# A change to a kernel

A Trainium2 kernel in raw Bass. Each change is traced through the code before it is run; then its result is given, and at the end why.

## The inputs

The reference program's inputs, by name, type and shape:

~~~text
x: float32 [8, 512, 512]
ctx_768: float32 [8, 512, 384]
L0_xattn_Wv: float32 [256, 512]
L0_xattn_bv: float32 [256]
L0_xattn_Wt: float32 [256, 384]
L0_xattn_bt: float32 [256]
L0_ffn_w1: float32 [2048, 512]
L0_ffn_conv_w: float32 [2048, 1, 3]
L0_ffn_conv_b: float32 [2048]
L0_ffn_w2: float32 [512, 2048]
L1_xattn_w_q: float32 [512, 512]
L1_xattn_b_q: float32 [512]
L1_xattn_w_k: float32 [384, 512]
L1_xattn_b_k: float32 [512]
L1_xattn_w_v: float32 [384, 512]
L1_xattn_b_v: float32 [512]
L1_xattn_w_o: float32 [512, 512]
L1_xattn_b_o: float32 [512]
L1_ffn_W_r: float32 [512, 512]
L1_ffn_W_k: float32 [512, 512]
L1_ffn_W_v: float32 [512, 512]
L1_ffn_mu_r: float32 [512]
L1_ffn_mu_k: float32 [512]
~~~

## The kernel

This version passes the check below. Parts that the changes do not touch are left out, as marked.

~~~python
from contextlib import ExitStack
import numpy as np
import concourse.bass as bass
from concourse import mybir
F32 = mybir.dt.float32
F16 = mybir.dt.float16
BF16 = mybir.dt.bfloat16
ALU = mybir.AluOpType
ACT = mybir.ActivationFunctionType
AX = mybir.AxisListType
P = 128
B, S, D = 8, 512, 512
DC, H0, F = 384, 256, 2048
NH, DH = 16, 32
TT = S // P
KD, KC, KH, KF = D // P, DC // P, H0 // P, F // P
NG = 4
EPS_LN = 1e-5
EPS_DEN = 1e-8
ROUND = 1.5 * 2.0 ** 23
WS = 64.0
# ... lines 22 to 34 stand in the diff
            eng.nop(nofuse=True)
def starts():
    each = lambda names, value: {n: value for n in names.split()}
    norm = lambda batch: each("st mv z", 1 + batch * TT) | each("ve rstd", 1 + batch) | each("T", 1 + batch * KD)
    a = each("hi lo bias const ws wp wm wt raw0 raw1", 0) | norm(0) | each(
        "x cf zh zl ch cl proj pf sq ph pl norm root rec nmr dot w y add", 1)
    f = each("wd ws wt wq c tm", 0) | norm(0) | each("am r1 r2", 1) | each(
        "h y c1 g t c3 pk c2 aT am2 rs2 bc s2b u gq ga l2 res", 1) | each("nmr", 3) | each("zh zl", 1 + KD)
# ... lines 43 to 51 stand in the diff
        X = ctx.enter_context(nc.sbuf_tensor("X", [P, B * TT * D], F32))
        ident = ctx.enter_context(nc.sbuf_tensor("ident", [P, P], F32))
        ones = ctx.enter_context(nc.sbuf_tensor("ones", [P, P], F32))
        mhalf = ctx.enter_context(nc.sbuf_tensor("mhalf", [P, TT], F32))
        pairs = [ctx.enter_context(nc.psum_tensor(f"bank{i}", [P, 2, 512], F32)) for i in range(4)]
# ... lines 57 to 64 stand in the diff
                   wq=sm("wq", [P, 2 * KD * D], F16), wkv=sm("wkv", [P, 4 * KC * D], F16),
                   mu=sm("mu", [P, 2 * KD]), omu=sm("omu", [P, 2 * KD]))
        rows_of = lambda x, lo, hi: x[:, lo * S:hi * S].rearrange("p (c s) -> p c s", s=S)
        zz, cx = env["zz"], env["cx"]
        env.update(rows_of=rows_of, zh=rows_of(zz, 0, KD), zl=rows_of(zz, KD, 2 * KD),
                   cf=cx[:, 0:2 * KC * S].bitcast(F32).rearrange("p (c s) -> p c s", s=S),
                   ch=rows_of(cx, 2 * KC, 3 * KC), cl=rows_of(cx, 3 * KC, 4 * KC),
                   z=env["wkv"][:, 0:2 * TT * D].bitcast(F32).rearrange("p (q d) -> p q d", d=D))
        with ExitStack() as ffn:
            raw = [ffn.enter_context(nc.sbuf_tensor(n, [P, k], F32))
                   for n, k in (("w1raw", KD * F + 4 * KH * S), ("w2raw", KD * F))]
            fm = lambda n, shape, dt=F32: ffn.enter_context(nc.sbuf_tensor("f_" + n, shape, dt))
            env.update(w1q=raw[0][:, 0:KD * F // 2].bitcast(F16), cb=fm("cb", [P, KF]), cwm=fm("cwm", [P, 3 * KF]),
                       am=fm("am", [P, TT]), s1=fm("s1", [P, TT]), rs1=fm("rs1", [P, TT]),
                       wm=fm("wm", [P, 2]), wr=fm("wr", [P, 2]), nround=fm("nround", [P, 1]), round_c=fm("round", [P, 1]))
            f_sem = lambda n: sems["f"][n]
            f_tally = lambda n, per: Tally(f_sem(n), per)
            env.update(f=dict(st=fm("st", [P, TT, 6]), mv=fm("mv", [P, TT, 2]), ve=fm("ve", [P, TT]),
                              rstd=fm("rstd", [P, TT]), z=env["z"]),
                       f_am=f_tally("am", 3), f_r1=f_tally("r1", TT), f_r2=f_tally("r2", TT))
            f_tile = lambda b, q: tile(0 if isinstance(b, int) and b == B else b, q)
            env.update(f_norm=norm_tools(dict(env, tile=f_tile), env["f"], f_sem, f_tally, parts=True))
            cosine_attention(env, x_d, ctx_d, wv_d, bv_d, wt_d, bt_d, raw, w1_d, w2_d, cw_d, cb_d)
            ternary_ffn(env, raw, w2_d, ctx_d, wq_d, wk_d)
        softmax_attention(env, ctx_d, bq_d, bk_d, wvv_d, bvv_d, wo_d, bo_d, wr_d, wkk_d, mur_d, muk_d)
        channel_mix(env, wvo_d, out_d)
def credit(e, env, stage):
    for n, value in starts()[stage].items():
        if value:
            e.sem_inc(env["sems"][stage][n], value)
def norm_tools(env, a, sem, tally, load=None, parts=False):
    nc, X, tile = env["nc"], env["X"], env["tile"]
    st, mv, ve, rstd, z = a["st"], a["mv"], a["ve"], a["rstd"], a["z"]
    s_st, s_mv, s_ve, s_rstd, s_z, s_T = (tally(n, per) for n, per in
                                          (("st", TT), ("mv", TT), ("ve", 1), ("rstd", 1), ("z", TT), ("T", KD)))
    def stats(e, b, q):
        if load is not None and q == 0:
            load.wait(e, b, 1)
        e.bn_stats(st[:, q, :], tile(b, q)).then_inc(s_st.sem, 1)
    def moments(e, b):
        for q in range(TT):
            s_st.wait(e, b, q + 1)
            e.bn_aggr(mv[:, q, :], st[:, q, :]).then_inc(s_mv.sem, 1)
    def normalise(e, b, tiles=range(TT)):
        if 0 in tiles:
            s_rstd.wait(e, b, 1)
            s_T.wait(e, b, 0)
        for q in tiles:
            e.tensor_scalar(z[:, q, :], tile(b, q), mv[:, q, 0:1], rstd[:, q:q + 1],
                            ALU.subtract, ALU.mult).then_inc(s_z.sem, 1)
    def vector(e, b):
        for q in range(TT):
            stats(e, b, q)
        moments(e, b)
        normalise(e, b)
    def pool(e, b):
        s_mv.wait(e, b, TT)
        s_z.wait(e, b, 0)
        e.tensor_scalar(ve[:, :], mv[:, :, 1], EPS_LN, None, ALU.add).then_inc(s_ve.sem, 1)
        s_ve.wait(e, b, 1)
        e.tensor_tensor(rstd[:, :], ve[:, :], env["mhalf"][:, :], ALU.pow).then_inc(s_rstd.sem, 1)
    def chunk(e, b, c, bank, src=None):
        for q in range(TT):
            last = e.transpose(bank[:, q * P:(q + 1) * P], (src or z)[:, q, c * P:(c + 1) * P], env["ident"][:, :])
        last.then_inc(s_T.sem, 1)
    def tensor(e, b, T, free, ready=None, src=None):
        (ready or s_z).wait(e, b, TT)
        for c in range(KD):
            free.wait(e, b, max(c - 1, 0))
            chunk(e, b, c, T[c % 2], src)
    if parts:
        return stats, moments, normalise, pool, chunk, tensor, s_T, s_z, s_rstd
    return vector, pool, tensor, s_T, s_z
def load_split(items, s_raw, s_hi, s_lo):
    def sync(e, which=range(len(items))):
        for n in which:
            src, stage, hi, lo = items[n]
            e.dma_start(stage.rearrange("p (c n) -> p c n", n=src.shape[2]), src).then_inc(s_raw[n], 16)
    def scalar(e, which=range(len(items))):
        for n in which:
            src, stage, hi, lo = items[n]
            e.wait_ge(s_raw[n], 16)
            e.activation(hi, stage, ACT.Copy, scale=WS).then_inc(s_hi, 1)
    def vector(e, which=range(len(items))):
        for n in which:
            src, stage, hi, lo = items[n]
            e.wait_ge(s_hi, n + 1)
            e.scalar_tensor_tensor(lo, stage, WS, hi, ALU.mult, ALU.subtract).then_inc(s_lo, 1)
    return sync, scalar, vector
def batches(eng, first, last, body):
    with eng.Fori(first, last) as b:
        body(b)
def cosine_attention(env, x_d, ctx_d, wv_d, bv_d, wt_d, bt_d, raw, w1_d, w2_d, cw_d, cb_d):
    nc, X, tile, banks, ident, ones = (env[k] for k in ("nc", "X", "tile", "banks", "ident", "ones"))
    with ExitStack() as ctx:
        sb = lambda n, shape, dt=F32: ctx.enter_context(nc.sbuf_tensor("a_" + n, shape, dt))
        sem = lambda n: env["sems"]["a"][n]
        a = dict(st=sb("st", [P, TT, 6]), mv=sb("mv", [P, TT, 2]), ve=sb("ve", [P, TT]), rstd=sb("rstd", [P, TT]),
                 z=env["z"])
        zh, zl, cf, ch, cl = (env[k] for k in ("zh", "zl", "cf", "ch", "cl"))
        wvh, wvl = sb("wvh", [P, KD * H0], F16), sb("wvl", [P, KD * H0], F16)
        wth, wtl = sb("wth", [P, KC * H0], F16), sb("wtl", [P, KC * H0], F16)
        bias = sb("bias", [P, 2 * KH])
        stage = raw[0][:, KD * F:]
        pf, sq = (stage[:, k * 2 * KH * S:(k + 1) * 2 * KH * S].rearrange("p (m s) -> p m s", s=S) for k in range(2))
# ... lines 170 to 173 left out
        z, mv, rstd = a["z"], a["mv"], a["rstd"]
# ... lines 175 to 177 left out
        PARTS = (4, 8)
# ... lines 179 to 182 left out
        T, PB, NT, NV, DB = banks[0:2] + banks[6:8], banks[2:4], banks[4], banks[5], banks[6:8] + banks[2:4]
        tally = lambda n, per, by=1: Tally(sem(n), per, by)
        s_x, s_cf = tally("x", 1, 16), tally("cf", 1, 16)
        s_hi, s_lo, s_bias, s_const, s_ws = (sem(n) for n in ("hi", "lo", "bias", "const", "ws"))
        s_raw, LOADED = [sem(f"raw{i}") for i in range(2)], 32
# ... lines 188 to 196 left out
        stats, moments, normalise, ln_p, chunk, ln_t, s_T, s_z, s_rstd = norm_tools(env, a, sem, tally, s_x, parts=True)
        f_stats, f_moments, f_normalise, f_ln_p, f_chunk, _, f_T, f_z, f_rstd = \
# ... lines 199 to 208 left out
        def _(e):
# ... lines 210 to 228 left out
        def _(e):
# ... lines 230 to 233 left out
            e.affine_select(out=ident[:, :], in_=ident[:, :], compare_op=ALU.not_equal, fill=1.0,
                            base=0, pattern=[[-1, P]], channel_multiplier=1).then_inc(s_const, 1)
            e.memset(nround[:, :], -ROUND).then_inc(s_const, 1)
            e.memset(round_c[:, :], ROUND).then_inc(s_const, 1)
            def context(b):
                s_ch.wait(e, b, 1)
                e.tensor_tensor(cl[:, :, :], cf[:, :, :], ch[:, :, :], ALU.subtract).then_inc(s_cl.sem, 1)
            def split(b, i):
# ... lines 242 to 245 left out
                e.tensor_tensor(pl[:, m, :], pf[:, m, :], ph[:, m, :], ALU.subtract).then_inc(s_pl.sem, 1)
            def add(b):
                for q in range(TT):
                    s_y.wait(e, b, q + 1)
                    e.tensor_tensor(tile(b, q), tile(b, q), y[:, q % 2, :], ALU.add).then_inc(s_add.sem, 1)
            def centre(b):
                s_rstd.wait(e, b, 1)
                e.tensor_tensor(nmr[:, :], mv[:, :, 0], rstd[:, :], ALU.mult).then_inc(s_nmr.sem, 1)
                s_nmr.wait(e, b, 1)
                e.tensor_scalar(nmr[:, :], nmr[:, :], -1.0, None, ALU.mult).then_inc(s_nmr.sem, 1)
# ... lines 256 to 258 left out
            def step(b, last):
                split(b, 0)
                split(b, 1)
                if not last:
                    ln_p(e, b + 1)
                    centre(b + 1)
                split(b, 2)
                split(b, 3)
                if not last:
                    context(b + 1)
                if b == STATS_AT + 1:
                    f_ln_p(e, 0)
                add(b)
            steps(e, step)
        @block.scalar
        def _(e):
            def high(b, c):
                s_proj.wait(e, b, 0)
                s_T.wait(e, b, c + 1)
                e.activation(zh[:, c, :], T[c][:, :], ACT.Copy).then_inc(s_zh.sem, 1)
            def project(b, i):
# ... lines 280 to 290 left out
                e.activation(ph[:, m, :], pf[:, m, :], ACT.Copy).then_inc(s_ph.sem, 1)
            def normalised(b, q):
                s_nmr.wait(e, b, 2)
                s_T.wait(e, b, 0)
                e.activation(z[:, q, :], tile(b, q), ACT.Identity, bias=nmr[:, q:q + 1], scale=rstd[:, q:q + 1])\
                    .then_inc(s_z.sem, 1)
            def context(b):
                s_cf.wait(e, b, 1)
                s_proj.wait(e, b, KH - 2 * KH)
                e.activation(ch[:, :, :], cf[:, :, :], ACT.Copy).then_inc(s_ch.sem, 1)
# ... lines 301 to 323 left out
            def high_f(c):
                s_proj.wait(e, B, 0)
                f_T.wait(e, 0, c + 1)
                e.activation(zh[:, c, :], T[c][:, :], ACT.Copy).then_inc(s_zh.sem, 1)
# ... lines 328 to 331 left out
            def step(b, last):
                for i in range(2 * KH):
                    project(b, i)
                root_t(b)
                if not last:
                    context(b + 1)
                    normalised(b + 1, 0)
                    normalised(b + 1, 1)
                else:
                    for q in range(TT):
                        rescaled(q)
                root_v(b)
                if not last:
                    normalised(b + 1, 2)
                    normalised(b + 1, 3)
                    if b in QUANT:
                        settled(QUANT[b])
                    for c in range(KD):
                        high(b + 1, c)
                else:
                    for c in range(KD):
                        high_f(c)
            steps(e, step)
        @block.vector
        def _(e):
            def low(b, c):
                s_zh.wait(e, b, c + 1)
                e.tensor_tensor(zl[:, c, :], T[c][:, :], zh[:, c, :], ALU.subtract).then_inc(s_zl.sem, 1)
# ... lines 360 to 365 left out
            def total(i):
                e.wait_ge(s_ws, PARTS[0] if i == 0 else sum(PARTS) + 1)
                lo = i * PARTS[0]
                e.tensor_reduce(totals[:, i:i + 1], wsum[:, lo:lo + PARTS[i]], AX.X, ALU.add).then_inc(s_ws, 1)
            def weight_scale(i):
                e.wait_ge(s_wp, i + 1)
                e.tensor_scalar(wm[:, i:i + 1], NV[:, 8 + i:9 + i], 1.0 / (F * D), 1e-5, ALU.mult, ALU.max).then_inc(s_wm, 1)
# ... lines 373 to 378 left out
            def quantised(i):
                piece = raw[0][:, i * F:(i + 1) * F]
                e.wait_ge(s_ws, PARTS[0])
                e.tensor_scalar(piece, piece, wr[:, 0:1], 1.0, ALU.mult, ALU.min).then_inc(s_wt, 1)
                e.wait_ge(s_wt, 2 * i + 1)
                e.tensor_scalar(piece, piece, -1.0, ROUND, ALU.max, ALU.add).then_inc(s_wt, 1)
            def token_scales():
# ... lines 386 to 388 left out
                e.tensor_scalar(rs1[:, :], am[:, :], 1e-5, 1.0 / 127.0, ALU.max, ALU.mult).then_inc(s_am.sem, 1)
# ... lines 390 to 395 left out
            def low_f(c):
                s_zh.wait(e, B, c + 1)
                e.tensor_tensor(zl[:, c, :], T[c][:, :], zh[:, c, :], ALU.subtract).then_inc(s_zl.sem, 1)
# ... lines 399 to 412 left out
            def weigh(b, q):
# ... lines 414 to 416 left out
                e.tensor_tensor(y[:, q % 2, :], DB[q][:, :], w[:, q % 2, :], ALU.mult).then_inc(s_y.sem, 1)
# ... lines 418 to 425 left out
            def step(b, last):
                if not last:
                    tokens(b + 1)
                else:
                    s_T.wait(e, b, KD)
# ... lines 431 to 465 left out
        def _(e):
            e.wait_ge(s_const, 4)
            def project(b, i):
# ... lines 469 to 481 left out
                for c in range(k):
                    cols = slice(c * H0 + (m % KH) * P, c * H0 + (m % KH + 1) * P)
# ... lines 484 to 517 left out
            def transposed(b, c, prev=None):
                if c == 0:
                    if b == B:
                        s_r2.wait(e, 0, TT)
                    else:
                        s_z.wait(e, b, TT)
                if prev is not None and c < 2:
                    s_zl.wait(e, prev, c + 1)
                if prev is not None and c >= 2:
                    s_y.wait(e, prev, c - 1)
                (f_chunk if b == B else chunk)(e, 0 if b == B else b, c, T[c])
# ... lines 529 to 531 left out
            def step(b, last):
                for i in range(2 * KH):
                    project(b, i)
                    if b == 3 and i == 0:
                        total(0)
                norms_t(b)
                norms_v(b, (0, 1))
                dots(b, 0)
                norms_v(b, (2, 3))
                for q in range(1, TT):
                    dots(b, q)
                if last:
                    total(1)
                for c in range(KD):
                    transposed(b + 1, c, b)
            steps(e, step)
def ternary_ffn(env, raw, w2_d, ctx_d, wq_d, wk_d):
    nc, X, banks, ident, ones = (env[k] for k in ("nc", "X", "banks", "ident", "ones"))
    tile = lambda b, q: env["tile"](0 if isinstance(b, int) and b == B else b, q)
    with ExitStack() as ctx:
        sb = lambda n, shape, dt=F32: ctx.enter_context(nc.sbuf_tensor("f_" + n, shape, dt))
        sem = lambda n: env["sems"]["f"][n]
        tally = lambda n, per, by=1: Tally(sem(n), per, by)
        z, mv, rstd = (env["f"][k] for k in ("z", "mv", "rstd"))
# ... lines 556 to 574 left out
        part, top, s2b = slot32("cx", 2), slot32("cx", 6), slot32("cx", 7)
# ... lines 576 to 582 left out
        GROUPS = ((0, NG), (NG, 14), (14, KF))
# ... lines 584 to 602 left out
        stats, moments, normalise, ln_p, chunk, ln_t, s_T, s_z, s_rstd = env["f_norm"]
# ... lines 604 to 620 left out
        def slot(e, b, r):
            if r < NQ:
                s_l2.wait(e, b - 1, r + NQ + 1 if r + NQ + 1 < KF else s_l2.per)
# ... lines 624 to 635 left out
        def _(e):
# ... lines 637 to 645 left out
        def _(e):
# ... lines 647 to 663 left out
            def step(b, odd, has_a, has_c, ahead, ahead2, extra=False):
                for j in range(KF):
                    if has_c:
                        for r in in_step(lambda r: SCALED[r] - KF, j):
                            scaled(b - 2, odd, r)
                    if has_a:
                        for r in in_step(lambda r: SCALED[r], j):
                            scaled(b - 1, 1 - odd, r)
                    if ahead2 and j == 9:
                        ln_p(e, b + 2)
                        centre(b + 2)
                    if j not in DIRECT:
                        tap(b, odd, j)
# ... lines 677 to 682 left out
        def _(e):
            def high(b, odd, c, bank):
                s_h.wait(e, b - 1, 0)
                s_T.wait(e, b, c + 1)
                e.activation(zh(odd, c), bank[:, :], ACT.Copy).then_inc(s_zh.sem, 1)
# ... lines 688 to 730 left out
            def step(b, odd, has_a, has_c, ahead, ahead2, extra=False):
                for j in range(KF):
                    mine = []
                    if has_c:
                        mine += [(b - 2, odd, r) for r in in_step(lambda r: act_step(r) - KF, j) if on_act(r)]
                    if has_a:
                        mine += [(b - 1, 1 - odd, r) for r in in_step(act_step, j) if on_act(r)]
                    middle(b, odd, j)
                    if j not in DIRECT:
                        late(b, odd, j)
                    for m in mine:
                        whole(*m)
                    if j >= 2:
                        silu(b, odd, j - 2, has_c if j - 2 < NG else has_a)
                    elif has_a:
                        silu(b - 1, 1 - odd, KF - 2 + j, has_c)
                    if has_a and j == 7:
                        spread_out(b - 1)
                    if not has_a and j < TT:
                        normalised(1, j)
                    if not has_a and j in (4, 6, 8, 10):
                        settled(j // 2 - 2)
                    if has_a and not has_c and j == 1:
                        e.wait_ge(s_ws, 1)
                        e.activation(w2sum[:, :], AB[:, :], ACT.Copy).then_inc(s_wq, 1)
                    if ahead2 and j >= 12:
                        normalised(b + 2, j - 12)
                    late_by = 0 if has_a else 2
                    if ahead and j - late_by in (4, 5):
                        rescaled(b + 1, 2 * (j - late_by - 4))
                        rescaled(b + 1, 2 * (j - late_by - 4) + 1)
                    if ahead or extra:
                        for c in in_step(lambda c: (10, 11, 11, 12)[c] if c < KD else -1, j):
                            high(b + 1, 1 - odd, c, zbank(c))
# ... lines 765 to 784 left out
        def _(e):
# ... lines 786 to 803 left out
            def low(b, odd, c, bank):
                s_zh.wait(e, b, c + 1)
                e.tensor_tensor(zl(odd, c), bank[:, :], zh(odd, c), ALU.subtract).then_inc(s_zl.sem, 1)
# ... lines 807 to 821 left out
            def largest(b, odd, k):
                lo, hi = GROUPS[k]
# ... lines 824 to 915 left out
        def _(e):
            def linear1(b, odd, j):
# ... lines 918 to 920 left out
                for c in range(KD):
                    cols = slice(c * F + j * P, c * F + (j + 1) * P)
# ... lines 923 to 953 left out
            def transposed(b, c, has_c, extra):
                if c == 0:
                    (s_z if extra else s_r2).wait(e, b, TT)
                    s_s2b.wait(e, b - 1, 0)
                elif has_c:
                    s_res.wait(e, b - 3, c)
                chunk(e, b, c, zbank(c))
            def step(b, odd, has_a, has_c, ahead, ahead2, extra=False):
                for j in range(KF):
                    linear1(b, odd, j)
                    if has_c:
                        for r in in_step(lambda r: SECOND[r] - KF, j):
                            linear2(b - 2, r)
                    if has_a:
                        for r in in_step(lambda r: SECOND[r], j):
                            linear2(b - 1, r, ahead or extra)
                    if not has_a and j == 15:
                        e.wait_ge(s_wq, 1)
                        s_zl.wait(e, b + 1, 1)
                        for i in range(KF):
                            last = e.matmul(AB[:, :], ident16[:, :], w2q[:, i * D:(i + 1) * D],
                                            start=(i == 0), stop=(i == KF - 1))
                        last.then_inc(s_ws, 1)
                    if has_a and j == 4:
                        if not has_c:
                            e.wait_ge(s_wq, 2)
                        maxima(b - 1)
                    if has_a and j == 7:
                        spread(b - 1)
                    if ahead or extra:
                        for c in in_step(lambda c: (10, 11, 12, 12)[c] if c < KD else -1, j):
                            transposed(b + 1, c, has_c, extra)
# ... lines 986 to 997 left out
def softmax_attention(env, ctx_d, bq_d, bk_d, wv_d, bv_d, wo_d, bo_d, wr_d, wkk_d, mur_d, muk_d):
    nc, X, tile, banks, pairs, ident, ones = (env[k] for k in ("nc", "X", "tile", "banks", "pairs", "ident", "ones"))
# ... lines 1000 to 1015 left out
    with ExitStack() as ctx:
        sb = lambda n, shape, dt=F32: ctx.enter_context(nc.sbuf_tensor("s_" + n, shape, dt))
        sem = lambda n: env["sems"]["s"][n]
        tally = lambda n, per, by=1: Tally(sem(n), per, by)
        z = sb("z", [P, TT, D])
        a = dict(st=sb("st", [P, TT, 6]), mv=sb("mv", [P, TT, 2]), ve=sb("ve", [P, TT]), rstd=sb("rstd", [P, TT]),
                 z=z)
# ... lines 1023 to 1031 left out
        QA, KA = sb("QA", [P, NG, 4, S], F16), sb("KA", [P, NG, 4, S], F16)
# ... lines 1033 to 1037 left out
        zf = zz[:, :].bitcast(F32).rearrange("p (c s) -> p c s", s=S + 1)
        xh, xl = rows_of(cx, 0, 2 * KD), rows_of(cx, 2 * KD, 4 * KD)
        flat = lambda x: x.rearrange("p m h s -> p (m h s)").bitcast(F32)
        raw_k, raw_r = flat(QA[:, 0:2, :, :]), flat(QA[:, 2:4, :, :])
        part = [flat(KA[:, 0:1, :, :])[:, k * S:(k + 1) * S] for k in range(2)]
        xf = [flat(KA[:, 1:2, :, :])[:, k * S:(k + 1) * S] for k in range(2)] + [qkf[:, :]]
# ... lines 1044 to 1048 left out
        s_hi, s_lo, s_b, s_c = (sem(n) for n in ("hi", "lo", "b", "c"))
        s_raw = [sem(f"raw{i}") for i in range(4)]
# ... lines 1051 to 1063 left out
        s_part, s_xf, s_xh, s_xl = (tally(n, 2 * KD) for n in ("part", "xf", "xh", "xl"))
        norm_env = dict(env, tile=lambda b, q: tile(0 if isinstance(b, int) and b == B else b, q))
        stats, moments, normalise, ln_p, chunk, ln_t, s_T, s_z, s_rstd = norm_tools(norm_env, a, sem, tally, parts=True)
# ... lines 1067 to 1072 left out
        def steps(step, e, unrolled=False):
# ... lines 1074 to 1088 left out
        def stack(e, b, m, w):
# ... lines 1090 to 1094 left out
            high = qkh[m % 2]
            parts = ((high, high, qkl), (high, qkl, high))[w]
# ... lines 1097 to 1102 left out
        def _(e):
# ... lines 1104 to 1112 left out
            def step(b, m, first, last):
                proj, nxt, div, late = what(b, m, first, last)
                if m == 0 and not last:
                    context(b + 1)
                maximum_row(b, m)
                if nxt and not (first and m == 0):
                    stack(e, *nxt, 1)
                if proj:
                    stack(e, *proj, 0)
                if last and m == 2:
                    e.wait_ge(s_sc.sem, s_sc.count(b, 16 * 2))
                    e.wait_ge(s_raw[2], 32)
                    e.dma_start(raw_k.rearrange("p (c n) -> p c n", n=D), wkk_d.rearrange("(c p) n -> p c n", p=P))\
                        .then_inc(s_raw[2], 16)
# ... lines 1127 to 1143 left out
        def _(e):
            def context(b):
                s_ch.wait(e, b, KC)
                e.tensor_tensor(cl[:, :, :], cf[:, :, :], ch[:, :, :], ALU.subtract).then_inc(s_cl.sem, 1)
            def low(b, m, w):
                s_sh[(m - 1) % NG][w].wait(e, b, NSH if m else 0)
                s_qkh.wait(e, b, 2 * m + w + 1)
                e.tensor_tensor(qkl[:, w, :], qkf[:, :], qkh[m % 2][:, w, :], ALU.subtract).then_inc(s_qkl.sem, 1)
            def summed(b, m, p, i):
# ... lines 1153 to 1155 left out
                e.tensor_tensor(into, into, other, ALU.add).then_inc(s_sum.sem, 1)
            def divided(b, m):
                s_o.wait(e, b, 0)
                s_ah.wait(e, b, m + 1)
                e.tensor_tensor(atl[:, m, :], AT[:, m % 2, :], ath[:, m, :], ALU.subtract).then_inc(s_al.sem, 1)
            def mixed(i):
# ... lines 1162 to 1165 left out
                e.tensor_tensor(xl[:, i, :], xf[i % 3], xh[:, i, :], ALU.subtract).then_inc(s_xl.sem, 1)
            def step(b, m, first, last):
# ... lines 1168 to 1187 left out
                if last and m == 1:
                    s_p.wait(e, b, 2 * NG - 1)
                    e.memset(zf[:, :, 0:1], 0.0).then_inc(s_c, 1)
                    e.wait_ge(s_raw[2], 32)
                    e.tensor_scalar(omu[:, :], mu[:, :], -1.0, 1.0, ALU.mult, ALU.add).then_inc(s_c, 1)
# ... lines 1193 to 1201 left out
                e.tensor_tensor(tile(b, m), tile(b, m), bo[:, :], ALU.add).then_inc(s_bo.sem, 1)
# ... lines 1203 to 1218 left out
            for q in range(TT):
                e.wait_ge(s_ah.sem, s_ah.count(B - 1, NG) + q)
                cols = slice(q * P, (q + 1) * P)
# ... lines 1222 to 1224 left out
        def _(e):
            def high(b, c, bank):
                s_p.wait(e, b, -1)
                s_T.wait(e, b, c + 1)
                e.activation(zh[:, c, :], bank[:, :], ACT.Copy).then_inc(s_zh.sem, 1)
            def context(b, c):
                s_cf.wait(e, b, 1)
                s_vp.wait(e, b, 0)
                e.activation(ch[:, c, :], cf[:, c, :], ACT.Copy).then_inc(s_ch.sem, 1)
            def queries(b, m, w, bank=None):
# ... lines 1235 to 1241 left out
                e.activation(qkh[m % 2][:, w, :], qkf[:, :], ACT.Copy).then_inc(s_qkh.sem, 1)
# ... lines 1243 to 1262 left out
            def numerators(b, m):
                s_al.wait(e, b, m - 1)
                e.wait_ge(s_pv.sem, s_pv.count(b, 16 * (m + 1)))
                e.activation(AT[:, m % 2, :], NUM[:, :], ACT.Copy).then_inc(s_av.sem, 1)
            def divided(b, m):
# ... lines 1268 to 1271 left out
                e.activation(ath[:, m, :], AT[:, m % 2, :], ACT.Copy).then_inc(s_ah.sem, 1)
            def rows(b, m):
                s_mT.wait(e, b, m + 1)
                s_md[(m - 1) % NG].wait(e, b, 1 if m else 0)
                e.activation(mrow[:, :], MX[0][0:4 * TT, 0:P], ACT.Copy, scale=-1.0 / MS).then_inc(s_mrow.sem, 1)
            def shifted(c):
                s_p.wait(e, B - 1, 2 * NG - 1)
                s_T.wait(e, B, c + 1)
                e.activation(zf[:, c, 1:S + 1], R7[:, :], ACT.Copy).then_inc(s_zh.sem, 1)
            def mix(i):
                if i < KD:
                    c = i
                    if i == 0:
                        e.wait_ge(s_sc.sem, s_sc.count(B - 1, 16 * 2))
                        e.wait_ge(s_c, 3)
                        s_vp.wait(e, B - 1, NG)
                    s_zh.wait(e, B, c + 1)
                    s_xf.wait(e, 0, max(i - 1, 0))
                    e.activation(part[i % 2], zf[:, c, 0:S], ACT.Copy, scale=omu[:, i:i + 1]).then_inc(s_part.sem, 1)
                if i:
                    s_xf.wait(e, 0, i)
                    e.activation(xh[:, i - 1, :], xf[(i - 1) % 3], ACT.Copy).then_inc(s_xh.sem, 1)
# ... lines 1294 to 1356 left out
            e.activation(mixed_h[1][0], raw_r, ACT.Copy, scale=WS).then_inc(s_hi, 1)
            s_o.wait(e, B - 1, 0)
            for q in range(TT):
                cols = slice(q * P, (q + 1) * P)
                e.wait_ge(s_an.sem, s_an.count(B - 1, NG) + q)
                e.activation(AT[:, 1, cols], AT[:, 1, cols], ACT.Identity, bias=bv[:, NG - 1:NG]).then_inc(s_ab.sem, 1)
                e.wait_ge(s_ab.sem, s_ab.count(B - 1, NG) + q)
                e.activation(ath[:, NG - 1, cols], AT[:, 1, cols], ACT.Copy).then_inc(s_ah.sem, 1)
        @block.vector
        def _(e):
            def low(b, c, bank):
                s_zh.wait(e, b, c + 1)
                e.tensor_tensor(zl[:, c, :], bank[:, :], zh[:, c, :], ALU.subtract)\
                    .then_inc(s_zl.sem, 1)
# ... lines 1371 to 1378 left out
            def divide(b, m):
                s_av.wait(e, b, m + 1)
                s_rc.wait(e, b, 2 * (m + 1))
                e.tensor_tensor(AT[:, m % 2, :], AT[:, m % 2, :], DEN[:, :], ALU.mult).then_inc(s_an.sem, 1)
# ... lines 1383 to 1387 left out
            def mix(i):
                s_part.wait(e, 0, i + 1)
                s_xl.wait(e, 0, max(i - 2, 0))
                if i == 2:
                    s_qkl.wait(e, B - 1, 2 * NG)
                e.scalar_tensor_tensor(xf[i % 3], zf[:, i % KD, 1:S + 1], mu[:, i:i + 1], part[i % 2],
                                       ALU.mult, ALU.add).then_inc(s_xf.sem, 1)
            def step(b, m, first, last):
# ... lines 1396 to 1398 left out
                for u in range(UNITS):
                    if last and m == 3:
                        if u == 1:
                            e.wait_ge(s_raw[2], 48)
                            s_p.wait(e, b, 2 * NG - 1)
                            e.tensor_scalar(mixed_h[0][0], raw_k, WS, None, ALU.mult).then_inc(s_lo, 1)
# ... lines 1405 to 1434 left out
            for i in range(TT):
                cols = slice(i * P, (i + 1) * P)
                reciprocals(B - 1, NG - 1, i, P)
                e.wait_ge(s_rc.sem, s_rc.count(B - 1, 2 * (NG - 1) + i + 1))
                e.tensor_tensor(AT[:, 1, cols], AT[:, 1, cols], DEN[:, cols], ALU.mult).then_inc(s_an.sem, 1)
# ... lines 1440 to 1446 left out
        def _(e):
# ... lines 1448 to 1455 left out
            def queries(b, m, w, c, bank=None):
                bank = bank or (7 if w else q_bank(m))
                n, k, xh, xl = (("q", KD, zh, zl), ("k", KC, ch, cl))[w]
# ... lines 1459 to 1464 left out
                cols = lambda x: lambda c: x[n][:, c * D + m * P:c * D + (m + 1) * P]
# ... lines 1466 to 1468 left out
            def values(b, m, t, i=None):
# ... lines 1470 to 1475 left out
                cols = lambda x: lambda c: x["v"][:, c * D + m * P:c * D + (m + 1) * P]
# ... lines 1477 to 1480 left out
            def maxima(b, m, q):
# ... lines 1482 to 1485 left out
                high = qkh[m % 2]
# ... lines 1487 to 1520 left out
            def transposed(b, c, end=False):
                if c == 0:
                    s_z.wait(e, b, TT)
                take(7)
                chunk(e, b, c, R7)
                reader[7] = (s_zh if end else s_zl, b, c + 1)
            def output(b, q, c, i=6, end=False):
# ... lines 1528 to 1539 left out
                cols = lambda x: lambda c: x["o"][:, c * D:(c + 1) * D]
                last = product(banks[i][:, :], rows(ath), rows(atl), cols(wh), cols(wl), c, NG)
                if c == NG - 1:
                    last.then_inc(s_o.sem, 1)
            def step(b, m, first, last):
                proj, nxt, div, late = what(b, m, first, last)
                if m == 0:
                    reader[6], reader[7] = ((s_qkf, b, 3), (s_qkf, b, 4)) if first else ((s_V, b, 1), (s_V, b, 2))
                def between(u):
# ... lines 1549 to 1557 left out
                    if not first:
# ... lines 1559 to 1571 left out
                if first and m == 0:
# ... lines 1573 to 1605 left out
            denominators(B - 1, NG - 1, 0)
            denominators(B - 1, NG - 1, 1)
            for c in range(2, NG):
                for q in range(TT):
                    output(B - 1, q, c, END_BANK[q], True)
def channel_mix(env, wvo_d, out_d):
    nc, X, tile, banks, ident = (env[k] for k in ("nc", "X", "tile", "banks", "ident"))
    with ExitStack() as ctx:
        sb = lambda n, shape, dt=F32: ctx.enter_context(nc.sbuf_tensor("m_" + n, shape, dt))
        sem = lambda n: env["sems"]["m"][n]
        tally = lambda n, per, by=1: Tally(sem(n), per, by)
        a = dict(st=sb("st", [P, TT, 6]), mv=sb("mv", [P, TT, 2]), ve=sb("ve", [P, TT]), rstd=sb("rstd", [P, TT]),
                 z=sb("z", [P, TT, D]))
# ... lines 1619 to 1624 stand in the diff
        kh, kl = sb("kh", [P, KD, S], F16), sb("kl", [P, KD, S], F16)
# ... lines 1626 to 1640 stand in the diff
        def _(e):
            ws(e)
            def store(b):
                s_x.wait(e, b, TT)
                s_out.wait(e, b, 0)
# ... lines 1646 to 1653 stand in the diff
            def mixed(b, first=0):
                for i in range(first, 2 * KD):
                    s_xh.wait(e, b, i + 1)
                    e.tensor_tensor(xl[:, i, :], xf[:, i % 3, :], xh[:, i, :], ALU.subtract).then_inc(s_xl.sem, 1)
            def squared(b):
                s_vp.wait(e, b, 0)
# ... lines 1660 to 1670 stand in the diff
            batches(e, 1, B - 1, lambda b: step(b, False))
# ... lines 1672 to 1686 stand in the diff
                if i > begun:
                    if i == 1:
                        s_kp.wait(e, b, 0)
                    if i == KD + 1:
# ... lines 1691 to 1697 stand in the diff
                    s_kp.wait(e, b, m + 1)
                    e.activation(kf[:, m % 2, :], KB[m % 2][:, :], ACT.Relu, scale=1 / WS).then_inc(s_kf.sem, 1)
                    s_kf.wait(e, b, m + 1)
                    s_kl.wait(e, b, max(m - 2, 0))
# ... lines 1702 to 1723 stand in the diff
            step(0, False, True)
            batches(e, 1, B - 1, lambda b: step(b, False))
            step(B - 1, True)
        @block.vector
        def _(e):
            def mix(b, i):
                c = i % KD
                s_part.wait(e, b, i + 1)
# ... lines 1732 to 1737 stand in the diff
                s_x.wait(e, b, max(q - 1, 0))
                e.scalar_tensor_tensor(y[:, q % 2, :], VB[q % 2][:, :], 1 / WS, r[:, q, :], ALU.mult, ALU.mult)\
                    .then_inc(s_y.sem, 1)
            def add(b, q):
                s_y.wait(e, b, q + 1)
# ... lines 1743 to 1749 stand in the diff
                        mix(b + 1, i)
                for q in range(TT):
                    if not last:
                        mix(b + 1, KD + q)
                    gated(b, q)
                    add(b, q)
            for i in range(KD, 2 * KD):
                mix(0, i)
            step(0, False, True)
            batches(e, 1, B - 1, lambda b: step(b, False))
            step(B - 1, True)
        @block.tensor
        def _(e):
# ... lines 1763 to 1768 left out
            def keys(b):
                for m in range(KD):
                    if m == 0:
                        s_xl.wait(e, b, KD)
                    s_kf.wait(e, b, max(m - 1, 0))
                    cols = lambda w: lambda c: w[:, c * D + m * P:c * D + (m + 1) * P]
                    product(KB[m % 2][:, :], cols(wh[0]), cols(wl[0]), lambda c: xh[:, c, :], lambda c: xl[:, c, :],
                            KD).then_inc(s_kp.sem, 1)
            def gates(b):
                for q in range(TT):
                    if q == 0:
                        s_xl.wait(e, b, 2 * KD)
                    s_r.wait(e, b, max(q - 1, 0))
                    rows = lambda x: lambda c: x[:, KD + c, q * P:(q + 1) * P]
                    product(RB[q % 2][:, :], rows(xh), rows(xl), lambda c: wh[1][:, c * D:(c + 1) * D],
                            lambda c: wl[1][:, c * D:(c + 1) * D], KD).then_inc(s_rp.sem, 1)
            def values(b):
                for q in range(TT):
                    if q == 0:
                        s_kl.wait(e, b, KD)
                    s_y.wait(e, b, max(q - 1, 0))
                    rows = lambda x: lambda c: x[:, c, q * P:(q + 1) * P]
                    product(VB[q % 2][:, :], rows(kh), rows(kl), lambda c: wh[2][:, c * D:(c + 1) * D],
# ... lines 1792 to 1799 stand in the diff
                values(b)
            step(0, False, True)
            batches(e, 1, B - 1, lambda b: step(b, False))
            step(B - 1, True)
def kernel(**inputs):
    import numpy as _np
    import concourse.bacc as _bacc
    from concourse import mybir as _mybir
    from concourse.bass_utils import run_bass_kernel_spmd as _run
    g = {k: _np.asarray(v) for k, v in inputs.items()}
    col = lambda v: v.reshape(-1, P).T
    wide = lambda v: _np.broadcast_to(v, (P, v.shape[0]))
    laid = [
        ("x", g["x"].reshape(B * S, D)),
        ("ctx", g["ctx_768"].transpose(0, 2, 1).reshape(B * DC, S)),
        ("wv0", g["L0_xattn_Wv"].T), ("bv0", col(g["L0_xattn_bv"])),
        ("wt0", g["L0_xattn_Wt"].T), ("bt0", col(g["L0_xattn_bt"])),
        ("w1", g["L0_ffn_w1"].T),
        ("cw", g["L0_ffn_conv_w"].reshape(KF, P, 3).transpose(1, 0, 2).reshape(P, 3 * KF)),
        ("cb", col(g["L0_ffn_conv_b"])),
        ("w2", g["L0_ffn_w2"].T),
# ... lines 1821 to 1824 left out
        ("wr", g["L1_ffn_W_r"].T), ("wkk", g["L1_ffn_W_k"].T), ("wvo", g["L1_ffn_W_v"].T),
# ... lines 1826 to 1837 left out
~~~

## The check

Each version is built for the chip and then run in the instruction-level simulator with its race detector on. The run must end, and the outputs must be finite and agree with the reference within bounds. A version can fail by a data race, a semaphore race, a deadlock, NaN or inf, wrong values, a read of memory that it has not written, or a refusal by the build. The simulator fills memory that was never written with NaN and refuses most reads of bytes that still belong to an earlier tile.

## Change 1, to the kernel above

~~~diff
--- before.py
+++ after.py
@@ -22,13 +22,13 @@
 MROW = 3 * DH
 MS = 64.0
 class Tally:
-    def __init__(self, sem, per, by=1):
-        self.sem, self.per, self.by = sem, per, by
+    def __init__(self, sem, per, by=1, base=0):
+        self.sem, self.per, self.by, self.base = sem, per, by, base
     def count(self, b, k):
-        return b * (self.per * self.by) + k * self.by + 1
+        return b * (self.per * self.by) + k * self.by + 1 + self.base
     def wait(self, eng, b, k):
         n = self.count(b, k)
-        if isinstance(n, int) and n <= 1:
+        if isinstance(n, int) and n <= 1 + self.base:
             return
         eng.wait_ge(self.sem, n)
         if not isinstance(n, int) and eng.engine in (mybir.EngineType.Pool, mybir.EngineType.DVE, mybir.EngineType.SP):
@@ -43,9 +43,11 @@
     s = each("hi lo b c raw0 raw1 raw2 raw3", 0) | norm(1) | each("zh zl", 1 + KD) | each("ch", 1 + KC) | each("cf", 17) | each(
         "cl p qkf qkh qkl vp V mx red mT mrow sc ex pv sum dn av rc an ab ah al o res bo part xf xh xl", 1) | each(
         "shq0 shk0 shq1 shk1 shq2 shk2 shq3 shk3 md0 md1 md2 md3", 1)
-    m = each("hi lo raw", 0) | norm(1) | each("zf", 1 + KD) | each("part xf xh xl", 1 + KD) | each(
+    m = each("hi lo raw", 0) | norm(1) | each("zf", 1 + TT) | each("zth ztl", TT) | each(
+        "zT", 2 * TT * 16) | each("part xf xh xl", 1 + KD) | each(
         "kp kf kk kh kl rp r vp y x out", 1)
     return dict(a=a, f=f, s=s, m=m)
+AGAIN = (("m", "zth", "w"), ("m", "ztl", "y"), ("m", "zT", "add"))
 def program(nc, x_d, ctx_d, wv_d, bv_d, wt_d, bt_d, w1_d, cw_d, cb_d, w2_d,
             wq_d, bq_d, wk_d, bk_d, wvv_d, bvv_d, wo_d, bo_d, wr_d, wkk_d, wvo_d, mur_d, muk_d, out_d):
     with ExitStack() as ctx:
@@ -57,8 +59,11 @@
         banks = [pairs[i // 2][:, i % 2, :] for i in range(8)]
         def tile(b, q):
             return X[:, bass.ds(b * (TT * D) + q * D, D)]
-        sems = {stage: {n: ctx.enter_context(nc.semaphore(f"{stage}_{n}")) for n in names}
+        again = {(stage, name) for stage, name, _ in AGAIN}
+        sems = {stage: {n: ctx.enter_context(nc.semaphore(f"{stage}_{n}")) for n in names if (stage, n) not in again}
                 for stage, names in starts().items()}
+        for stage, name, first in AGAIN:
+            sems[stage][name] = sems["a"][first]
         env = dict(nc=nc, X=X, ident=ident, ones=ones, mhalf=mhalf, banks=banks, pairs=pairs, tile=tile, sems=sems)
         sm = lambda n, shape, dt=F32: ctx.enter_context(nc.sbuf_tensor("sm_" + n, shape, dt))
         env.update(zz=sm("zz", [P, 2 * KD * (S + 1)], F16), cx=sm("cx", [P, 4 * KD * S], F16),
@@ -1619,6 +1624,9 @@
         zz, cx, wq, wkv, mu, omu = (env[k] for k in ("zz", "cx", "wq", "wkv", "mu", "omu"))
         stage = sb("stage", [P, KD * D])
         zf = zz[:, :].bitcast(F32).rearrange("p (c s) -> p c s", s=S + 1)
+        zth, ztl = sb("zth", [P, TT, D], F16), sb("ztl", [P, TT, D], F16)
+        zTh, zTl = sb("zTh", [P, KD, S], F16), sb("zTl", [P, KD, S], F16)
+        z, mv, rstd = a["z"], a["mv"], a["rstd"]
         part, xf = sb("part", [P, 2, S]), sb("xf", [P, 3, S])
         xh, xl = (cx[:, k * 2 * KD * S:(k + 1) * 2 * KD * S].rearrange("p (c s) -> p c s", s=S) for k in range(2))
         kf, kk = sb("kf", [P, 2, S]), sb("kk", [P, 3, S])
@@ -1626,15 +1634,16 @@
         r, y = sb("r", [P, TT, D]), sb("y", [P, 2, D])
         wh = [wq[:, 0:KD * D], wkv[:, 0:KD * D], sb("wvh", [P, KD * D], F16)[:, :]]
         wl = [wq[:, KD * D:], wkv[:, KD * D:2 * KD * D], sb("wvl", [P, KD * D], F16)[:, :]]
-        T, KB, RB, VB = banks[0:2], banks[2:4], banks[4:6], banks[6:8]
+        KB, RB, VB = banks[2:4], banks[4:6], banks[6:8]
         s_hi, s_lo = sem("hi"), sem("lo")
         s_raw = [sem("raw")]
-        s_zf = tally("zf", KD)
+        s_zf = tally("zf", TT)
+        s_zth, s_ztl, s_zT = (Tally(sem(n), k, by, B * TT) for n, k, by in (("zth", TT, 1), ("ztl", TT, 1), ("zT", 2 * TT, 16)))
         s_part, s_xf, s_xh, s_xl = (tally(n, 2 * KD) for n in ("part", "xf", "xh", "xl"))
         s_kp, s_kf, s_kk, s_kh, s_kl = (tally(n, KD) for n in ("kp", "kf", "kk", "kh", "kl"))
         s_rp, s_r, s_vp, s_y, s_x = (tally(n, TT) for n in ("rp", "r", "vp", "y", "x"))
         s_out = tally("out", 1, 16)
-        ln_v, ln_p, ln_t, s_T, s_z = norm_tools(env, a, sem, tally)
+        stats, moments, _, ln_p, _, _, _, s_z, s_rstd = norm_tools(env, a, sem, tally, parts=True)
         ws, wa, wvec = load_split([(wvo_d.rearrange("(c p) n -> p c n", p=P), stage[:, :], wh[2], wl[2])], s_raw, s_hi, s_lo)
         block = ctx.enter_context(nc.Block())
         @block.sync
@@ -1646,8 +1655,20 @@
                 e.dma_start(out_d[bass.ds(b, 1), :, :].rearrange("o (q p) d -> p (o q) d", p=P),
                             X[:, bass.ds(b * (TT * D), TT * D)].rearrange("p (q d) -> p q d", d=D))\
                     .then_inc(s_out.sem, 16)
-            store(0)
-            batches(e, 1, B, store)
+            def transposed(b):
+                for q in range(TT):
+                    cols = slice(q * P, (q + 1) * P)
+                    s_zth.wait(e, b, q + 1)
+                    e.dma_start_transpose(zTh[:, :, cols], zth[:, q, :]).then_inc(s_zT.sem, 16)
+                    s_ztl.wait(e, b, q + 1)
+                    e.dma_start_transpose(zTl[:, :, cols], ztl[:, q, :]).then_inc(s_zT.sem, 16)
+            def step(b, last):
+                if not last:
+                    transposed(b + 1)
+                store(b)
+            step(0, False)
+            batches(e, 1, B - 1, lambda b: step(b, False))
+            step(B - 1, True)
             s_out.wait(e, B, 0)
         @block.gpsimd
         def _(e):
@@ -1660,11 +1681,19 @@
                 for m in range(KD):
                     s_kh.wait(e, b, m + 1)
                     e.tensor_tensor(kl[:, m, :], kk[:, m % 3, :], kh[:, m, :], ALU.subtract).then_inc(s_kl.sem, 1)
+            def joined(b):
+                s_xf.wait(e, b, 0)
+                for q in range(TT):
+                    s_zT.wait(e, b, 2 * (q + 1))
+                    cols = slice(q * P, (q + 1) * P)
+                    e.tensor_tensor(zf[:, :, 1 + q * P:1 + (q + 1) * P], zTh[:, :, cols], zTl[:, :, cols], ALU.add)\
+                        .then_inc(s_zf.sem, 1)
             def step(b, last):
                 if not last:
                     ln_p(e, b + 1)
                 squared(b)
                 if not last:
+                    joined(b + 1)
                     mixed(b + 1)
             mixed(0, KD)
             step(0, False)
@@ -1672,15 +1701,13 @@
             step(B - 1, True)
         @block.scalar
         def _(e):
-            def transposed(b):
-                s_xf.wait(e, b, 0)
-                for c in range(KD):
-                    s_T.wait(e, b, c + 1)
-                    e.activation(zf[:, c, 1:S + 1], T[c % 2][:, :], ACT.Copy).then_inc(s_zf.sem, 1)
+            def high(b, q):
+                s_z.wait(e, b, q + 1)
+                e.activation(zth[:, q, :], z[:, q, :], ACT.Copy).then_inc(s_zth.sem, 1)
             def mix(b, i, begun=0):
                 if i < 2 * KD:
                     c = i % KD
-                    s_zf.wait(e, b, c + 1)
+                    s_zf.wait(e, b, TT)
                     s_xf.wait(e, b, max(i - 1, begun))
                     e.activation(part[:, i % 2, :], zf[:, c, 0:S], ACT.Copy, scale=omu[:, i:i + 1])\
                         .then_inc(s_part.sem, 1)
@@ -1691,7 +1718,7 @@
                         s_rp.wait(e, b, 0)
                     s_xf.wait(e, b, i)
                     e.activation(xh[:, i - 1, :], xf[:, (i - 1) % 3, :], ACT.Copy).then_inc(s_xh.sem, 1)
-            def keys(b):
+            def keys(b, last):
                 s_vp.wait(e, b, 0)
                 for m in range(KD):
                     s_kk.wait(e, b, max(m - 1, 0))
@@ -1702,22 +1729,23 @@
                     e.activation(kk[:, m % 3, :], kf[:, m % 2, :], ACT.Square).then_inc(s_kk.sem, 1)
                     s_kk.wait(e, b, m + 1)
                     e.activation(kh[:, m, :], kk[:, m % 3, :], ACT.Copy).then_inc(s_kh.sem, 1)
+                    if m >= KD - 2 and not last:
+                        for q in range(2 * (m - KD + 2), 2 * (m - KD + 3)):
+                            high(b + 1, q)
             def gate(b, q):
                 s_y.wait(e, b, 0)
                 s_rp.wait(e, b, q + 1)
                 e.activation(r[:, q, :], RB[q % 2][:, :], ACT.Sigmoid, scale=1 / WS).then_inc(s_r.sem, 1)
             def step(b, last, first=False):
-                keys(b)
-                if not last:
-                    transposed(b + 1)
+                keys(b, last)
                 if first:
                     wa(e)
                 for q in range(TT):
-                    if not last:
-                        mix(b + 1, q)
                     gate(b, q)
+                    if not last and q:
+                        mix(b + 1, q - 1)
                 if not last:
-                    for i in range(TT, 2 * KD + 1):
+                    for i in range(TT - 1, 2 * KD + 1):
                         mix(b + 1, i)
             for i in range(KD, 2 * KD + 1):
                 mix(0, i, KD)
@@ -1732,6 +1760,13 @@
                 s_xl.wait(e, b, max(i - 2, 0))
                 e.scalar_tensor_tensor(xf[:, i % 3, :], zf[:, c, 1:S + 1], mu[:, i:i + 1], part[:, i % 2, :],
                                        ALU.mult, ALU.add).then_inc(s_xf.sem, 1)
+            def normalise(b, q):
+                s_rstd.wait(e, b, 1)
+                e.tensor_scalar(z[:, q, :], tile(b, q), mv[:, q, 0:1], rstd[:, q:q + 1],
+                                ALU.subtract, ALU.mult).then_inc(s_z.sem, 1)
+            def low(b, q):
+                s_zth.wait(e, b, q + 1)
+                e.tensor_tensor(ztl[:, q, :], z[:, q, :], zth[:, q, :], ALU.subtract).then_inc(s_ztl.sem, 1)
             def gated(b, q):
                 s_r.wait(e, b, q + 1)
                 s_vp.wait(e, b, q + 1)
@@ -1743,7 +1778,13 @@
                 e.tensor_tensor(tile(b, q), tile(b, q), y[:, q % 2, :], ALU.add).then_inc(s_x.sem, 1)
             def step(b, last, first=False):
                 if not last:
-                    ln_v(e, b + 1)
+                    for q in range(TT):
+                        stats(e, b + 1, q)
+                    moments(e, b + 1)
+                    for q in range(TT):
+                        normalise(b + 1, q)
+                    for q in range(TT):
+                        low(b + 1, q)
                     if first:
                         wvec(e)
                     for i in range(KD):
@@ -1792,8 +1833,6 @@
                             lambda c: wl[2][:, c * D:(c + 1) * D], KD).then_inc(s_vp.sem, 1)
             def step(b, last, first=False):
                 keys(b)
-                if not last:
-                    ln_t(e, b + 1, T, s_zf)
                 gates(b)
                 if first:
                     e.wait_ge(s_lo, 1)
~~~

### Trace

1. The hunks, in order.
 - `Tally` gains `base`.
 - `starts()["m"]`: `zf` starts at 1+TT=5, and `zth`, `ztl` (4 each) and `zT` (128) are new.
 - `AGAIN` maps m.zth, m.ztl and m.zT onto a.w, a.y and a.add.
 - channel_mix gains the fp16 buffers `zth`, `ztl`, `zTh` and `zTl`, drops PSUM banks 0 and 1, and gets new tallies.
 - Sync gains `transposed`, with eight transposing DMAs per batch, placed before `store`.
 - Pool gains `joined`, which writes `zf`.
 - Scalar swaps `transposed` for `high`, and its mixes shift by one gate.
 - Vector splits `ln_v` into stats, moments, normalise and low.
 - Tensor loses `ln_t`.

2. Tally arithmetic. Stage a starts `w`, `y` and `add` at 1. `s_y.wait(e, b, q + 1)` and the loop in `add` give TT increments per batch, so over 8 batches `y` and `add` reach 33. The tally of `w` is in left-out lines. The m credits add 4, 4 and 128, giving 37, 37 and 161. `count(1, 0)` is 4+0+1+32=37 for zth and ztl, and 128+0+1+32=161 for zT. These agree. Where `credit` is called for m is left out, so nothing is concluded from it.

3. Space per partition. X is 65536 bytes, ident and ones 1024, zz 8208, cx 16384, wq 8192 and wkv 12288. In m: z 8192, stage 8192, the four new buffers 16384, part and xf 10240, kf and kk 10240, kh and kl 8192, r 8192, y 4096, wvh and wvl 8192. The total is about 193.5 thousand bytes plus small tiles, well under the roughly 208 KiB that remains. Space closes.

4. Operands. `e.dma_start_transpose(zTh[:, :, cols], zth[:, q, :])` is issued from sync, has 2-byte elements, 128 partitions and an SBUF destination. The Trainium skill's page "DMA: Bandwidth & Descriptors" allows that form on HWDGE. The input [128, 512] gives 4 blocks of [128, 128], matching the output [128, 4, 128]. All transposes come from one stream, so the two-stream corruption does not arise. `joined` on Pool touches only SBUF.

5. Is z overwritten early, now that `s_T.wait(e, b, 0)` is gone? Readers of z for batch 1 are `high(1, q)` on scalar and `low(1, q)` on vector. `low` waits `s_zth.wait(e, b, q + 1)` for each q before vector reaches normalise(2, ·). So high(1, q) has finished. `low` also gets its read-after-write on z through scalar's wait on s_z. Closed.

6. Is zth overwritten while a DMA reads it? In step 0 scalar's mix(1, ·) executes `s_zf.wait(e, b, TT)`. Pool's last zf increment for batch 1 follows `s_zT.wait(e, b, 8)`, count 1+32+128+128=289, which needs all eight DMAs. high(2, q) comes later on scalar, so zth is free. low(2, q) waits on high(2, q), so ztl is free. The DMAs of batch 2 wait on zth, so zTh and zTl are past joined(1). Closed for every batch.

7. zf. joined(1) waits xf count 1·8+0+1=9. The start of 5 plus the four mix(0, 4..7) increments makes 9. The scalar reads of zf precede the xf increments through `part`. Column 0 is not written. The zf start 5 equals count(1, 0). Closed.

8. Deadlock? In step 0 pool's ln_p(1) follows the moments, vector normalises, and scalar's high(1, 0..1) sits after m=2 of keys(0), which needs only kp, kk and kl. Vector's low then passes, sync's DMAs run and joined(1) follows. Scalar's gates 0 to 3 need s_rp(0, ·) and s_y(0, 0), none needing gated(0, ·). Mixes 0 to 2 interleave with them, and vector's mix(1, 0..3) waits on part and xl, supplied by scalar and by pool's mixed(1). The last trip skips everything with `not last`. Sync then stores. No cycle appears.

9. The zT waits inside a batch. Sync, batch 1, issues DMA 1 (zTh, q=0), DMA 2 (zTl, q=0), DMA 3 (zTh, q=1) and so on to DMA 8, each with `.then_inc(s_zT.sem, 16)`. Between them sync waits only on zth and ztl, never on s_zT. Pool's waits are q=0: 161+32=193; q=1: 225; q=2: 257; q=3: 289. Can the wait for 193 be met by other increments than those of DMAs 1 and 2? When vector has run all four lows, all eight DMAs can be in flight. DMA 3 is not ordered after the completion of DMA 1.

10. Issue order on sync does not close this. The same skill page says completion is not FIFO per issuing engine, and that two DMAs in flight on one semaphore let an intermediate wait pass before the earlier one has landed. With 161 at the start, 32 increments from any mix of DMAs 1 to 8 reach 193. Pool's read of `zTh[:, :, cols]` for q=0 could then precede DMA 1's data. Only the wait for 289, the full batch, is unambiguous, and the add for q=0 does not sit behind it.

11. How other code treats this. `store` waits `s_out.wait(e, b, 0)` before the next DMA on that semaphore. In softmax, `e.wait_ge(s_raw[2], 32)` stands before the DMA that raises it to 48, because Pool waits for 32. Those lines order each new increment behind the completion of the earlier ones. `transposed` has no such line.

12. Remaining places. Banks 0 and 1 are merely unused. Tensor's gates still wait on xl. `store(b)` still waits on x.

13. Weighing. The reuse arithmetic, buffer lifetimes and engine order close. The finding is the set of intermediate waits on zT (193, 225, 257), which increments of unordered DMAs can meet. This exists at batch 1 on every schedule as an ordering gap, and shows first as a semaphore race, with a data race on zTh as its consequence. The residual doubt is whether the detector takes same-queue DMAs as ordered. The forecast is a semaphore race.

Verdict before the run: it fails with a semaphore race (chance of passing: 27 in 100).

### Result

The version failed with a semaphore race.

~~~text
SemaphoreRace: Pool (I-14871) waits for semaphore $134 a_add >= 193, which can be met by SP (I-14759) (incremented it to 177), SP (I-14761) (incremented it to 193) and also by SP (I-14763) (incremented it to 209), SP (I-14765) (incremented it to 225): on hardware the wait may pass after either.
~~~

## Trying a fix

Steps 9 and 10 found it: Pool's wait for 193 on a_add, the first `s_zT` wait in `joined`, can count SP's later DMAs (209, 225) instead of 177 and 193. A repair needs one wait for the batch's full 289; that also removes 225 and 257.

~~~diff
--- before.py
+++ after.py
@@ -1684,6 +1684,6 @@
             def joined(b):
                 s_xf.wait(e, b, 0)
+                s_zT.wait(e, b, 2 * TT)
                 for q in range(TT):
-                    s_zT.wait(e, b, 2 * (q + 1))
                     cols = slice(q * P, (q + 1) * P)
                     e.tensor_tensor(zf[:, :, 1 + q * P:1 + (q + 1) * P], zTh[:, :, cols], zTl[:, :, cols], ALU.add)\
~~~

At batch 1 the count 289 is 161 plus all eight increments of 16, so no subset meets it. Batch 2's DMAs follow `high`, which follows scalar's wait on `zf` and hence this wait. The DMAs never wait for `joined`, so no cycle arises, and space is unchanged. What remains is a hidden fault: the transpose layout, the rounding of the fp16 halves, or the reused semaphores. That risk is moderate. Chance of passing: 84 in 100.

The patched version passed the check.

The pass confirms that one wait for all eight increments removes the race; the patched version was not run on a chip. The patch cures the fault with more order than needed: the add for q=0 now waits for the transposes of q=1 to 3 too, giving up that overlap. "A repair needs one wait for the batch's full 289" is too strict: a semaphore for each q's pair of DMAs, waited for in full, would also do. The forecast's "The DMAs never wait for `joined`" is false from batch 2 on: they wait for the previous batch's `joined` through scalar's `zf` wait, which closes no cycle.

## Why change 1 failed

A wait on a shared semaphore proves that given DMAs have landed only if no other DMA's increment can fill its count. The rule comes from the message and from the Trainium skill's page "DMA: Bandwidth & Descriptors".

Before the change no DMA stood here: scalar waited for `s_T`, raised by TensorE transposes, which complete in program order.

On a chip the results could be wrong: the same page reports stale data observed on trn2 from this sharing. This kernel was not run on one.

The trace in hindsight. The forecast was right, and steps 9 and 10 decided it. False in step 8: `keys(0)` "needs only kp, kk and kl"; scalar also executes `s_kf.wait(e, b, m + 1)`, met by its own preceding activation, so no cycle follows. The result settles step 13's doubt for this wait: the detector does not take the increments of these same-queue DMAs on one semaphore as landing in order. The patched version rests on what step 10 noted, that only the full count of 289 is unambiguous.

To carry over. When a change makes a consumer wait for partial counts on a semaphore that several DMAs raise, check that each later DMA is ordered after the completion of the DMAs that the wait counts, or after the wait itself, or that each awaited group has its own semaphore; otherwise wait for the full count of all the DMAs that can be in flight. Issue order on one queue is not enough.
